# A change to a kernel

A Trainium2 kernel in raw Bass. Each change is traced through the code before it is run; then its result is given, and at the end why.

## The inputs

From the reference program:

~~~python
kernel_name = 'mk_vit_tower_d1_tok_img512_r4_0fbce1'
~~~

The reference program's inputs, by name, type and shape:

~~~text
x: float32 [16, 128, 60, 108]
L0_tok_W: float32 [128, 6272]
L0_tok_b: float32 [128]
L0_attn_qkv_w: float32 [384, 128]
L0_attn_qkv_b: float32 [384]
L0_attn_out_w: float32 [128, 128]
L0_attn_out_b: float32 [128]
L0_ffn_ln1_g: float32 [128]
L0_ffn_ln1_b: float32 [128]
L0_ffn_Wq: float32 [128, 128]
L0_ffn_bq: float32 [128]
L0_ffn_Wk: float32 [128, 128]
L0_ffn_bk: float32 [128]
L0_ffn_Wv: float32 [128, 128]
L0_ffn_bv: float32 [128]
L0_ffn_Wo: float32 [128, 128]
L0_ffn_bo: float32 [128]
L0_ffn_gate_W: float32 [128, 8]
L0_ffn_gate_b: float32 [8]
L0_ffn_W1: float32 [8, 128, 512]
L0_ffn_b1: float32 [8, 512]
L0_ffn_W2: float32 [8, 512, 128]
L0_ffn_b2: float32 [8, 128]
~~~

## The kernel

This version passes the check below. Parts that the changes do not touch are left out, as marked.

~~~python
from contextlib import ExitStack
import numpy as np
import concourse.bass as bass
from concourse import mybir
F32 = mybir.dt.float32
F32R = mybir.dt.float32r
BF16 = mybir.dt.bfloat16
U16 = mybir.dt.uint16
ALU = mybir.AluOpType
ACT = mybir.ActivationFunctionType
AX = mybir.AxisListType
B, C, HI, WI = 16, 128, 60, 108
KH, STRIDE, PAD = 7, 3, 3
HO, WO = (HI + 2 * PAD - KH) // STRIDE + 1, (WI + 2 * PAD - KH) // STRIDE + 1
TAPS = KH * KH
L = HO * WO
HL = L // 2
H, HD = 8, C // 8
KB = 120
NB = L // KB
GH = 4
NG = H // GH
ATT = 2
STEPS = 2 * NB
GROWS = GH * NB
TILES = 2 * GROWS
ONES_FROM = (0, 2, 6)
ONES = 2 * len(ONES_FROM)
AHEAD = 8
PER_STEP = 5
ROWS1_STEP = 10
PAIRS = ATT * NG * STEPS * 2
NP = 4
OUTS = ATT * NG * 2
E, FF = 8, 4 * C
FB = FF // C
EPS = 1e-5
SCALE = 1.0 / float(HD) ** 0.5
HROWS = HO // 2
XROWS = 37
XCOLS = (WI + 2 * PAD) // STRIDE
ROW0 = (0, 27)
BASE = (0, PAD)
CHUNKS = (((0, 11), (11, 10), (21, 10)), ((27, 11), (38, 11), (49, 11)))
CH = 3
CPI = 2 * CH
RAW_ROWS = 11
BIG_TAPS = 40
TERMS = ((0, 0), (0, 1), (1, 0), (1, 1), (0, 2), (2, 0))
SROWS = HD * len(TERMS)
MAXROW = C - 3
STACK_IN = 16 * len(TERMS)
def slot_uses():
    u = []
    for a in range(ATT):
        u += ["mean1", "var1", "q1", "k1", "v1"] if a == 1 else []
        u += [f"max{a}.{n}" for n in range(GROWS)] + [f"rows{a}0"]
        for g in range(NG):
            for s in range(STEPS):
                u += [f"s{a}{g}.{s}.{pair}" for pair in range(2)]
                if (g, s) == (0, ROWS1_STEP):
                    u += [f"rows{a}1"]
        u += [f"out{a}"]
    u += ["mean2", "var2"]
    for e in range(E):
        for f in range(FB):
            u += [f"h{e}.{f}"]
            if (e, f) == (0, 1):
                u += ["onehot", "weight"]
            if f == 2 and e + 1 < E:
                u += [f"mask{e + 1}"]
    return u + ["gw", "b2"]
T_INDEX = {name: n for n, name in enumerate(slot_uses())}
assert len(T_INDEX) % 2 == 0
T_PER = len(T_INDEX) // 2
def slot(use):
    return T_INDEX[use] % 2
def filled(i, use):
    return i * T_PER + (T_INDEX[use] // 2 + 1)
def before(i, use):
    return i * T_PER + T_INDEX[use] // 2
def pair_no(a, g, s, pair):
    return ((a * NG + g) * STEPS + s) * 2 + pair
LOADS = {
    "mean_w": [C, C], "ident": [C, C], "cos": [C, L], "sin": [C, L], "key": [KB, NB, E], "ones8": [E, C],
    "vecs": [C, 12], "b1": [C, E * FB], "q0": [C, C], "qp0": [C, C], "k0": [C, C], "kp0": [C, C], "v0": [C, C],
    "q1": [C, C], "k1": [C, C], "v1": [C, C], "bv0": [KB, C], "bv1": [KB, C],
    "o0": [C, NG, C], "o1": [C, NG, C], "gate_w": [C, E], "gate_b": [KB, NB, E],
    "w1": [C, E * FF], "w2": [C, E * FB, C], "b2": [E, C],
}
VEC = {n: k for k, n in enumerate(
    ["conv_b", "q0", "qp0", "k0", "kp0", "q1", "k1", "o0", "o1", "ln_g", "ln_b", "eps"])}
FILL = ({"split": 9, "tiles": 24, "rows0": 7, "rows1": TAPS},
        {"mean": 3, "var": 4, "split": 14, "tiles": 13, "rows0": 7, "rows1": TAPS})
PIECES = [(name, hf) for z in "qk" for hf in range(2) for name in (f"{z}0", f"{z}p0")] + [("v0", 0), ("v0", 1)]
EARLY = 2
HIGH_AT, MIDDLE_AT = 11, 15
def build(nc, x, w_conv, sel_rows, consts, out):
    with ExitStack() as ctx:
        def sb(name, shape, dt=F32):
            return ctx.enter_context(nc.sbuf_tensor(name, shape, dt))
        def psum(name, shape):
            return ctx.enter_context(nc.psum_tensor(name, shape, F32))
        def sem(name):
            return ctx.enter_context(nc.semaphore(name))
        T = [psum(f"T{s}", [128, 2, 512]) for s in range(2)]
        M = psum("M", [128, 2, 512])
        O = psum("O", [128, 512])
        CV = psum("CV", [128, 512])
        def halves(ap):
            return ap.rearrange("p (a b) -> p a b", a=2)
        def tv(use):
            return T[slot(use)][:, :, 0:HL]
        wch, wcl = sb("wch", [C, TAPS, C], F32R), sb("wcl", [C, TAPS, C], F32R)
        K = {name: sb(name, shape) for name, shape in LOADS.items()}
        selb = sb("selb", [E, E, C], BF16)
        def vec(name):
            return K["vecs"][:, VEC[name]:VEC[name] + 1]
        raw = [sb(f"raw{n}", [C, RAW_ROWS, WI]) for n in range(2)]
        xh = sb("xh", [C, XROWS, STRIDE, XCOLS], F32R)
        xl = sb("xl", [C, XROWS, STRIDE, XCOLS], F32R)
        hc, h1, nx = sb("hc", [C, L]), sb("h1", [C, L]), sb("nx", [C, L])
        xc, sq = sb("xc", [C, L]), sb("sq", [C, L])
        qk = sb("qk", [C, 2, L])
        parts = sb("parts", [C, 6, L], BF16)
        V = sb("V", [KB, NB, H, 32])
        rm2, rm = sb("rm2", [KB, GROWS, 2]), sb("rm", [KB, NG * GROWS])
        rmt, rmp = sb("rmt", [GROWS, KB]), sb("rmp", [GROWS, 3, KB], BF16)
        gt, gs = sb("gt", [KB, 6, NB, E]), sb("gs", [KB, 4, NB])
        onehotT, weightT = sb("onehotT", [E, L], BF16), sb("weightT", [E, L])
        P = [parts[:, 2 * n:2 * n + 2, :].rearrange("p a b -> p (a b)").bitcast(F32)[0:KB, :].rearrange(
            "p (j q) -> p j q", j=2) for n in range(3)] + [sq[0:KB, :].rearrange("p (j q) -> p j q", j=2)]
        xc0, sq0, nx0 = (parts[:, 2 * n:2 * n + 2, :].rearrange("p a b -> p (a b)").bitcast(F32) for n in range(3))
        big = sb("big", [128, H * 2 * L], BF16)
        stack = big[:, :].rearrange("p (s h n) -> p s h n", h=H, s=2)
        bigf = big[:, :].bitcast(F32)
        tok = bigf[:, 0:L]
        hid = [bigf[:, (1 + n) * L:(2 + n) * L] for n in range(3)]
        sel = bigf[:, 7 * L:8 * L]
        mask = [big[:, (10 + n) * L:(11 + n) * L] for n in range(2)]
        o_sb, sums = xc[:, 0:HL], xc[:, HL:L]
        on = [qk[:, g, :] for g in range(NG)]
        conv_w_loaded, consts_loaded = sem("conv_w_loaded"), sem("consts_loaded")
        weights_split, cleared = sem("weights_split"), sem("cleared")
        t_full, t_read = [sem(f"t_full{s}") for s in range(2)], [sem(f"t_read{s}") for s in range(2)]
        m_full, m_read = [sem(f"m_full{s}") for s in range(2)], [sem(f"m_read{s}") for s in range(2)]
        o_read = sem("o_read")
        conv_full, conv_read = sem("conv_full"), sem("conv_read")
        raw_in = [sem(f"raw_in{n}") for n in range(2)]
        x_high, x_split = sem("x_high"), sem("x_split")
        sq_ready, log_ready, rstd_ready, n_ready = sem("sq_ready"), sem("log_ready"), sem("rstd_ready"), sem("n_ready")
        stats_full, stats_read = sem("stats_full"), sem("stats_read")
        sq0_ready, rstd0_ready, n0_ready = sem("sq0_ready"), sem("rstd0_ready"), sem("n0_ready")
        piece_full, piece_read = sem("piece_full"), sem("piece_read")
        rope_ready = sem("rope_ready")
        high_ready, rest_ready, mid_ready, low_ready = (sem(f"{n}_ready") for n in ("high", "rest", "mid", "low"))
        ones_ready = sem("ones_ready")
        stacked = [sem(f"stacked{h}") for h in range(H)]
        rowmax_ready, rowmax_part, rowmax_in = sem("rowmax_ready"), sem("rowmax_part"), sem("rowmax_in")
        pv_done = sem("pv_done")
        sums_ready, inverse_ready, on_ready = sem("sums_ready"), sem("inverse_ready"), sem("on_ready")
        tok_ready = sem("tok_ready")
        gate_full, gate_read = sem("gate_full"), sem("gate_read")
        gate_step, gate_exp = sem("gate_step"), sem("gate_exp")
        down_done, acc_read = sem("down_done"), sem("acc_read")
        y_ready, stored = sem("y_ready"), sem("stored")
        held = {nc.vector.engine: sem("held_vector"), nc.gpsimd.engine: sem("held_gpsimd")}
        ALL_CONSTS = 16 * (len(LOADS) + 1)
        def hold(eng):
            eng.sem_inc(held[eng.engine], 1)
        def first(m):
            return isinstance(m, int) and m == 0
        def every_image(eng, body):
            body(0, True, True)
            with eng.Fori(1, B - 2) as i:
                body(i, True, True)
            body(B - 2, True, False)
            body(B - 1, False, False)
        block = ctx.enter_context(nc.Block())
        @block.sync
        def _(sp):
            def load_rows(m, half, chunks=range(CH)):
                for c in chunks:
                    row0, rows = CHUNKS[half][c]
                    n, b = CH * half + c, (CH * half + c) % 2
                    if not (isinstance(m, int) and CPI * m + n < 2):
                        sp.wait_ge(x_split, m * CPI + (n - 1))
                    sp.dma_start(raw[b][:, 0:rows, :], x[m, :, row0:row0 + rows, :]).then_inc(raw_in[b], 16)
            load_rows(0, 0)
            sp.dma_start(bigf[:, 0:BIG_TAPS * C].rearrange("p (t n) -> p t n", n=C),
                         w_conv[:, 0:BIG_TAPS, :]).then_inc(conv_w_loaded, 16)
            sp.dma_start(qk[:, :, :].rearrange("p a b -> p (a b)")[:, 0:(TAPS - BIG_TAPS) * C].rearrange(
                "p (t n) -> p t n", n=C), w_conv[:, BIG_TAPS:TAPS, :]).then_inc(conv_w_loaded, 16)
            for name in LOADS:
                sp.dma_start(K[name][:], consts[name]).then_inc(consts_loaded, 16)
            sp.dma_start(parts[:, :, :].rearrange("p a b -> p (a b)").bitcast(F32)[0:E, 0:E * C],
                         sel_rows).then_inc(consts_loaded, 16)
            load_rows(0, 1)
            load_rows(1, 0)
            def stack_heads(i, a):
                sp.wait_ge(low_ready, i * 2 * ATT + (2 * a + 2))
                for h in range(H):
                    if a == 0 and h == H - 2:
                        sp.wait_ge(stored, i * 16)
                    for r, (qp, kp) in enumerate(TERMS):
                        sp.dma_start(stack[HD * r:HD * (r + 1), :, h, :],
                                     parts[HD * h:HD * (h + 1), qp:4 + kp:3 + kp - qp, :]).then_inc(stacked[h], 16)
            def body(i, next_conv, load_ahead):
                if next_conv:
                    load_rows(i + 1, 1, range(CH - 1))
                sp.wait_ge(y_ready, i)
                stack_heads(i, 0)
                if next_conv:
                    load_rows(i + 1, 1, [CH - 1])
                if load_ahead:
                    load_rows(i + 2, 0, range(CH - 1))
                stack_heads(i, 1)
                if load_ahead:
                    load_rows(i + 2, 0, [CH - 1])
                sp.wait_ge(y_ready, i + 1)
                sp.dma_start(out[i], sel).then_inc(stored, 16)
            every_image(sp, body)
            sp.wait_ge(stored, B * 16)
        @block.tensor
        def _(pe):
            def mm(out_ap, lhsT, rhs, start=True, stop=True, **kw):
                return nc.tensor.matmul(out_ap, lhsT, rhs, start=start, stop=stop, skip_group_check=True, **kw)
            def project(i, use, w, src):
                pe.wait_ge(t_read[slot(use)], before(i, use))
                for hf in range(2):
                    last = mm(T[slot(use)][0:w.shape[-1], hf, 0:HL], w, src[:, hf * HL:(hf + 1) * HL])
                last.then_inc(t_full[slot(use)], 1)
            def conv_tap(m, half, tap):
                if tap == 0:
                    pe.wait_ge(x_split, m * CPI + CH * (half + 1))
                    pe.wait_ge(conv_read, m * 2 + half)
                kh, kw = divmod(tap, KH)
                r0 = BASE[half] + kh
                def window(t):
                    return t[:, r0:r0 + STRIDE * (HROWS - 1) + 1:STRIDE, kw % STRIDE, kw // STRIDE:kw // STRIDE + WO]
                acc = CV[:, 0:HL].rearrange("p (r w) -> p r w", w=WO)
                mm(acc, wch[:, tap, :], window(xh), start=(tap == 0), stop=False)
                mm(acc, wcl[:, tap, :], window(xh), start=False, stop=False)
                last = mm(acc, wch[:, tap, :], window(xl), start=False, stop=(tap == TAPS - 1))
                if tap == TAPS - 1:
                    last.then_inc(conv_full, 1)
            taps = []
            def fill(l, place, n=None):
                floor = TAPS if l == 0 else 0
                for _ in range(max(0, min(FILL[l][place] if n is None else n, len(taps) - floor))):
                    conv_tap(*taps.pop(0))
            def layernorm(i, l, src):
                project(i, f"mean{l}", K["mean_w"][:], src)
                if l == 1:
                    fill(l, "mean")
                pe.wait_ge(sq_ready, i * 2 + l)
                project(i, f"var{l}", K["mean_w"][:], sq[:])
                if l == 1:
                    fill(l, "var")
            def values(i):
                use = "v1"
                pe.wait_ge(t_read[slot(use)], before(i, use))
                for b in range(NB):
                    last = mm(T[slot(use)][0:KB, b // 3, (b % 3) * C:(b % 3 + 1) * C],
                              nx[:, b * KB:(b + 1) * KB], K["v1"][:])
                last.then_inc(t_full[slot(use)], 1)
            def first_mean(m):
                pe.wait_ge(conv_read, m * 2 + 2)
                for hf in range(2):
                    if not first(m):
                        pe.wait_ge(m_read[hf], m * ATT * TILES // 2)
                    last = mm(M[:, hf, 0:HL], K["mean_w"][:], hc[:, hf * HL:(hf + 1) * HL])
                last.then_inc(stats_full, 1)
            def first_variance(m):
                pe.wait_ge(sq0_ready, m + 1)
                for hf in range(2):
                    last = mm(M[:, hf, 0:HL], K["mean_w"][:], sq0[:, hf * HL:(hf + 1) * HL])
                last.then_inc(stats_full, 1)
            def piece(m, n):
                name, hf = PIECES[n]
                if n == 0:
                    pe.wait_ge(n0_ready, m + 1)
                    if not first(m):
                        pe.wait_ge(o_read, m * OUTS)
                pe.wait_ge(piece_read, m * len(PIECES) + n)
                if name == "v0":
                    for b in range(3):
                        t = (3 * hf + b) * KB
                        last = mm(O[0:KB, b * C:(b + 1) * C], nx0[:, t:t + KB], K["v0"][:])
                else:
                    last = mm(O[:, 0:HL], K[name][:], nx0[:, hf * HL:(hf + 1) * HL])
                last.then_inc(piece_full, 1)
            def scores_of(i, a, h, qb, hf, dst):
                return mm(dst[0:KB, hf, 0:HL], stack[0:MAXROW, 0, h, qb * KB:(qb + 1) * KB],
                          stack[0:MAXROW, 1, h, hf * HL:(hf + 1) * HL])
            def head_stacked(i, a, h):
                if a == 0 and h in ONES_FROM:
                    pe.wait_ge(ones_ready, i * ONES + 2 * (ONES_FROM.index(h) + 1))
                pe.wait_ge(stacked[h], i * ATT * STACK_IN + (a + 1) * STACK_IN)
            def max_pair(i, a, n):
                h, qb = divmod(n, NB)
                if qb == 0:
                    head_stacked(i, a, h)
                use = f"max{a}.{n}"
                pe.wait_ge(t_read[slot(use)], before(i, use))
                for hf in range(2):
                    last = scores_of(i, a, h, qb, hf, T[slot(use)])
                last.then_inc(t_full[slot(use)], 1)
            def max_tile(i, a, n):
                h, qb, hf = GH + n // (2 * NB), n // 2 % NB, n % 2
                if n % (2 * NB) == 0:
                    head_stacked(i, a, h)
                if a == 0 and n < 2:
                    pe.wait_ge(acc_read, i * E)
                    pe.wait_ge(stats_read, (i + 1) * 2)
                pe.wait_ge(m_read[hf], (i * ATT + a) * TILES // 2 + n // 2)
                scores_of(i, a, h, qb, hf, M).then_inc(m_full[hf], 1)
            def max_rows(i, a, g):
                use = f"rows{a}{g}"
                pe.wait_ge(t_read[slot(use)], before(i, use))
                if g == 0:
                    for n in range(GROWS - 2, GROWS):
                        pe.wait_ge(t_read[slot(f"max{a}.{n}")], filled(i, f"max{a}.{n}"))
                else:
                    pe.wait_ge(rowmax_ready, i * ATT + (a + 1))
                nc.tensor.transpose(T[slot(use)][0:GROWS, 0, 0:KB], rm[:, g * GROWS:(g + 1) * GROWS],
                                    K["ident"][0:KB, 0:KB]).then_inc(t_full[slot(use)], 1)
            def scores(i, a, g, s, pair):
                qh, kb = divmod(s, NB)
                if s == 0 and pair == 0:
                    pe.wait_ge(rowmax_in, i * ATT * NG * 48 + (a * NG + g + 1) * 48)
                use = f"s{a}{g}.{s}.{pair}"
                pe.wait_ge(t_read[slot(use)], before(i, use))
                for j in range(2):
                    h = GH * g + 2 * pair + j
                    last = mm(T[slot(use)][0:KB, j, 0:HL], stack[:, 1, h, kb * KB:(kb + 1) * KB],
                              stack[:, 0, h, qh * HL:(qh + 1) * HL])
                last.then_inc(t_full[slot(use)], 1)
            def weighted(i, a, g, s, n0=0, n1=HL):
                qh, kb = divmod(s, NB)
                if kb == 0:
                    pe.wait_ge(o_read, i * OUTS + ((a * NG + g) * 2 + qh))
                    if (a, g, qh) == (0, 0, 0):
                        pe.wait_ge(piece_read, (i + 1) * len(PIECES))
# ... lines 345 to 347 left out
                for j in range(GH):
                    last = mm(O[32 * j:32 * (j + 1), n0:n1], V[:, kb, GH * g + j, :],
                              P[pair_no(a, g, s, j // 2) % NP][:, j % 2, n0:n1], start=(kb == 0), stop=(kb == NB - 1),
                              tile_position=(0, 32 * j))
                    if j % 2 and n1 == HL:
                        last.then_inc(pv_done, 1)
            def attention(i, a, next_conv):
# ... lines 355 to 367 left out
                for s in range(STEPS):
                    for part in range(PER_STEP):
                        if part < 2:
                            scores(i, a, 0, s, part)
                        elif part == 2 and (s - 1) % NB == 0:
                            weighted(i, a, 0, s - 1)
                        elif part < 4 and s and (s - 1) % NB:
                            weighted(i, a, 0, s - 1, *((0, HL // 2), (HL // 2, HL))[part - 2])
                        if n < TILES:
                            max_tile(i, a, n)
# ... lines 378 to 387 left out
                weighted(i, a, 1, STEPS - 1)
                if a == 1 and next_conv:
                    first_mean(i + 1)
                use = f"out{a}"
                pe.wait_ge(t_read[slot(use)], before(i, use))
                pe.wait_ge(on_ready, i * OUTS + (a + 1) * NG * 2)
                for hf in range(2):
                    for g in range(NG):
                        last = mm(T[slot(use)][:, hf, 0:HL], K[f"o{a}"][:, g, :], on[g][:, hf * HL:(hf + 1) * HL],
                                  start=(g == 0), stop=(g == NG - 1))
                last.then_inc(t_full[slot(use)], 1)
            def down(i, n):
                e, f = divmod(n, FB)
                if f == 0:
                    pe.wait_ge(acc_read, i * E + e)
                    if e == 0:
                        pe.wait_ge(gate_read, i + 1)
                use = f"h{e}.{f}"
                pe.wait_ge(t_read[slot(use)], filled(i, use))
                for hf in range(2):
                    last = mm(M[:, hf, 0:HL], K["w2"][:, n, :], hid[n % 3][:, hf * HL:(hf + 1) * HL],
                              start=(f == 0), stop=(f == FB - 1))
                last.then_inc(down_done, 1)
            def gate_rows(i, use, src, step):
                pe.wait_ge(t_read[slot(use)], before(i, use))
                pe.wait_ge(gate_step, i * 8 + step)
                for b in range(NB):
                    last = nc.tensor.transpose(T[slot(use)][0:E, b // 3, (b % 3) * KB:(b % 3 + 1) * KB], src[:, b, :],
                                               K["ident"][0:KB, 0:KB])
                last.then_inc(t_full[slot(use)], 1)
            def experts(i, next_conv):
# ... lines 419 to 421 left out
                for hf in range(2):
                    pe.wait_ge(m_read[hf], (i + 1) * ATT * TILES // 2)
                for b in range(NB):
                    last = mm(M[0:KB, 0, b * E:(b + 1) * E], tok[:, b * KB:(b + 1) * KB], K["gate_w"][:])
                last.then_inc(gate_full, 1)
                for n in range(E * FB):
                    e, f = divmod(n, FB)
                    project(i, f"h{e}.{f}", K["w1"][:, n * C:(n + 1) * C], tok)
                    if n:
                        down(i, n - 1)
                    if next_conv and n + EARLY < len(PIECES):
                        piece(i + 1, n + EARLY)
                    if n == 1:
                        gate_rows(i, "onehot", gt[:, 4], 5)
                        gate_rows(i, "weight", gt[:, 5], 8)
                    if f == 2 and e + 1 < E:
                        use = f"mask{e + 1}"
                        pe.wait_ge(t_read[slot(use)], before(i, use))
# ... lines 440 to 447 left out
            def body(i, next_conv, load_ahead):
                taps[:] = [(i + 1, half, tap) for half in range(2) for tap in range(TAPS)] if next_conv else []
                attention(i, 0, next_conv)
                pe.wait_ge(t_read[slot("out0")], filled(i, "out0"))
                layernorm(i, 1, h1)
                pe.wait_ge(n_ready, i * 2 + 1)
                for use in ("q1", "k1"):
                    project(i, use, K[use][:], nx)
                values(i)
                attention(i, 1, next_conv)
                if next_conv:
                    first_variance(i + 1)
                pe.wait_ge(t_read[slot("out1")], filled(i, "out1"))
                layernorm(i, 2, xc)
                if next_conv:
                    for n in range(EARLY):
                        piece(i + 1, n)
                experts(i, next_conv)
            pe.wait_ge(weights_split, 3)
# ... lines 467 to 472 left out
            for n in range(len(PIECES)):
                piece(0, n)
            every_image(pe, body)
        @block.scalar
        def _(act):
            def evac_conv(m, half):
                act.wait_ge(conv_full, m * 2 + (half + 1))
                nc.scalar.activation(hc[:, half * HL:(half + 1) * HL], CV[:, 0:HL], ACT.Identity,
                                     bias=vec("conv_b")).then_inc(conv_read, 1)
            def layernorm(i, l):
                act.wait_ge(t_read[slot(f"mean{l}")], filled(i, f"mean{l}"))
                nc.scalar.activation(sq[:], xc[:], ACT.Square).then_inc(sq_ready, 1)
                use = f"var{l}"
                act.wait_ge(t_full[slot(use)], filled(i, use))
                nc.scalar.activation(halves(sq[:]), tv(use), ACT.Ln, bias=vec("eps")).then_inc(t_read[slot(use)], 1)
                act.wait_ge(t_read[slot(use)], filled(i, use))
                nc.scalar.activation(sq[:], sq[:], ACT.Exp, scale=-0.5).then_inc(rstd_ready, 1)
            def first_layernorm(m):
                act.wait_ge(stats_read, m * 2 + 1)
                nc.scalar.activation(sq0, xc0, ACT.Square).then_inc(sq0_ready, 1)
                act.wait_ge(stats_full, m * 2 + 2)
                nc.scalar.activation(halves(sq0), M[:, :, 0:HL], ACT.Ln, bias=vec("eps")).then_inc(stats_read, 1)
                act.wait_ge(stats_read, m * 2 + 2)
                nc.scalar.activation(sq0, sq0, ACT.Exp, scale=-0.5).then_inc(rstd0_ready, 1)
            def high(i, a):
                if a == 0:
                    act.wait_ge(rope_ready, i * 2 + 2)
                    act.wait_ge(piece_full, (i + 1) * len(PIECES))
                for z, name in enumerate(("q", "k")):
                    if a == 1:
                        use = f"{name}1"
                        act.wait_ge(t_full[slot(use)], filled(i, use))
                        nc.scalar.activation(halves(qk[:, z, :]), tv(use), ACT.Identity,
                                             bias=vec(use)).then_inc(t_read[slot(use)], 1)
                        act.wait_ge(t_read[slot(use)], filled(i, use))
                    nc.scalar.activation(parts[:, 3 * z, :], qk[:, z, :], ACT.Copy).then_inc(high_ready, 1)
            def middle(i, a):
                for z in range(2):
                    act.wait_ge(rest_ready, i * 2 * ATT + (2 * a + z + 1))
                    nc.scalar.activation(parts[:, 3 * z + 1, :], qk[:, z, :], ACT.Copy).then_inc(mid_ready, 1)
            def rows(i, a, g):
                use = f"rows{a}{g}"
                act.wait_ge(t_full[slot(use)], filled(i, use))
                nc.scalar.activation(rmt[:], T[slot(use)][0:GROWS, 0, 0:KB], ACT.Copy,
                                     scale=-1.0).then_inc(t_read[slot(use)], 1)
            def rows_in(i, a, g):
                act.wait_ge(ones_ready, (i + 1) * ONES)
                act.wait_ge(rowmax_part, i * 20 + (a * NG + g + 1) * 5)
                for part in range(3):
                    dst = stack[MAXROW + part:MAXROW + part + 1, 0, GH * g:GH * (g + 1), :]
                    act.dma_start(dst.rearrange("p h n -> p (h n)").rearrange("p (c q) -> p c q", q=KB), rmp[:, part, :]).then_inc(rowmax_in, 16)
            def exps(i, a, g, s):
                if g == 0 and s == 0:
                    for h in range(H):
                        act.wait_ge(stacked[h], i * ATT * STACK_IN + (a + 1) * STACK_IN)
                for pair in range(2):
                    n, use = pair_no(a, g, s, pair), f"s{a}{g}.{s}.{pair}"
                    act.wait_ge(pv_done, i * PAIRS + max(n - (NP - 1), 0))
                    act.wait_ge(t_full[slot(use)], filled(i, use))
                    nc.scalar.activation(P[n % NP][:, :, :], T[slot(use)][0:KB, :, 0:HL], ACT.Exp,
                                         scale=SCALE).then_inc(t_read[slot(use)], 1)
            def evac_out(i, k):
                act.wait_ge(pv_done, i * PAIRS + (k + 1) * 2 * NB)
                act.wait_ge(on_ready, i * OUTS + k)
                nc.scalar.activation(o_sb, O[:, 0:HL], ACT.Copy).then_inc(o_read, 1)
            def invert_sums(i, k):
                act.wait_ge(sums_ready, i * OUTS + (k + 1))
                nc.scalar.activation(sums, sums, ACT.Ln).then_inc(log_ready, 1)
                act.wait_ge(log_ready, i * OUTS + (k + 1))
                nc.scalar.activation(sums, sums, ACT.Exp, scale=-1.0).then_inc(inverse_ready, 1)
            def attention(i, a, next_conv):
                for g in range(NG):
                    k = (a * NG + g) * 2
                    if g == 0:
                        rows(i, a, 0)
                    rows_in(i, a, g)
                    for s in range(STEPS):
                        exps(i, a, g, s)
                        if s == 1 and g:
                            invert_sums(i, k - 1)
                        if s == NB:
                            evac_out(i, k)
                        if s == NB + 2:
                            invert_sums(i, k)
                        if g == 0 and s == ROWS1_STEP:
                            rows(i, a, 1)
                        if next_conv and (a, g, s) == (1, 1, 2):
                            evac_conv(i + 1, 1)
                    evac_out(i, k + 1)
                invert_sums(i, k + 1)
            def experts(i, next_conv):
# ... lines 564 to 567 left out
                for n in range(E * FB):
                    if next_conv and n == HIGH_AT:
                        high(i + 1, 0)
                    if next_conv and n == MIDDLE_AT:
                        middle(i + 1, 0)
                    e, f = divmod(n, FB)
# ... lines 574 to 578 left out
                    if n == 1:
                        for use, dst in (("onehot", onehotT), ("weight", weightT)):
                            act.wait_ge(t_full[slot(use)], filled(i, use))
                            nc.scalar.activation(halves(dst[:]), T[slot(use)][0:E, :, 0:HL],
                                                 ACT.Copy).then_inc(t_read[slot(use)], 1)
                    if f == 2 and e + 1 < E:
                        use = f"mask{e + 1}"
                        act.wait_ge(acc_read, i * E + e)
                        act.wait_ge(t_full[slot(use)], filled(i, use))
                        nc.scalar.activation(halves(mask[(e + 1) % 2]), tv(use), ACT.Copy).then_inc(t_read[slot(use)], 1)
            def body(i, next_conv, load_ahead):
                act.preload_act_table_set("natural_log_exp_and_others")
                attention(i, 0, next_conv)
                act.wait_ge(t_read[slot("out0")], filled(i, "out0"))
                if next_conv:
                    evac_conv(i + 1, 0)
                layernorm(i, 1)
                high(i, 1)
                middle(i, 1)
                attention(i, 1, next_conv)
                if next_conv:
                    first_layernorm(i + 1)
                layernorm(i, 2)
                experts(i, next_conv)
# ... lines 603 to 610 left out
        def _(dve):
# ... lines 612 to 624 left out
            def centre(i, l, src):
                use = f"mean{l}"
                dve.wait_ge(t_full[slot(use)], filled(i, use))
                nc.vector.tensor_tensor(halves(xc[:]), halves(src[:]), tv(use), ALU.subtract).then_inc(t_read[slot(use)], 1)
            def normalise(i, l):
                dve.wait_ge(rstd_ready, i * 2 + l)
                nc.vector.tensor_tensor(nx[:], xc[:], sq[:], ALU.mult).then_inc(n_ready, 1)
            def first_centre(m):
                dve.wait_ge(stats_full, m * 2 + 1)
                nc.vector.tensor_tensor(halves(xc0), halves(hc[:]), M[:, :, 0:HL], ALU.subtract).then_inc(stats_read, 1)
            def first_normalise(m):
                dve.wait_ge(rstd0_ready, m + 1)
                nc.vector.tensor_tensor(nx0, xc0, sq0, ALU.mult).then_inc(n0_ready, 1)
            def piece(m, n):
                name, hf = PIECES[n]
                at = slice(hf * HL, (hf + 1) * HL)
                if n == 0:
                    dve.wait_ge(n0_ready, m + 1)
                dve.wait_ge(piece_full, m * len(PIECES) + (n + 1))
                if name == "v0":
                    add_value_bias(0, hf, O[0:KB, 0:3 * C]).then_inc(piece_read, 1)
                    return
                z = "qk".index(name[0])
                if z == 1:
                    dve.wait_ge(rope_ready, m * 2 + 1)
                table, dst = ("sin", sq0) if "p" in name else ("cos", xc0)
                nc.vector.scalar_tensor_tensor(dst[:, at], O[:, 0:HL], vec(name), K[table][:, at],
                                               ALU.add, ALU.mult).then_inc(piece_read, 1)
                if n == 4 * z + 3:
                    dve.wait_ge(piece_read, m * len(PIECES) + (n + 1))
                    nc.vector.tensor_tensor(qk[:, z, :], xc0, sq0, ALU.add).then_inc(rope_ready, 1)
            def add_value_bias(a, bank, src):
                for b in range(3):
                    last = nc.vector.tensor_tensor(
                        V[:, 3 * bank + b, :, 0:HD], src[:, b * C:(b + 1) * C].rearrange("p (h d) -> p h d", d=HD),
                        K[f"bv{a}"][:, :].rearrange("p (h d) -> p h d", d=HD), ALU.add)
                return last
            def rest(i, a, z):
                n = i * 2 * ATT + (2 * a + z + 1)
                dve.wait_ge(high_ready, n)
                nc.vector.tensor_tensor(qk[:, z, :], qk[:, z, :], parts[:, 3 * z, :], ALU.subtract).then_inc(rest_ready, 1)
            def low(i, a, z):
                n = i * 2 * ATT + (2 * a + z + 1)
                dve.wait_ge(mid_ready, n)
                nc.vector.tensor_tensor(parts[:, 3 * z + 2, :], qk[:, z, :], parts[:, 3 * z + 1, :],
                                        ALU.subtract).then_inc(low_ready, 1)
            def values(i):
                use = "v1"
                dve.wait_ge(t_full[slot(use)], filled(i, use))
                for bank in range(2):
                    last = add_value_bias(1, bank, T[slot(use)][0:KB, bank, 0:3 * C])
                last.then_inc(t_read[slot(use)], 1)
            def reduce_pair(i, a, n):
                use = f"max{a}.{n}"
                dve.wait_ge(t_full[slot(use)], filled(i, use))
                nc.vector.tensor_reduce(rm[:, n:n + 1], T[slot(use)][0:KB, :, 0:HL], AX.XY,
                                        ALU.max).then_inc(t_read[slot(use)], 1)
            def reduce_tile(i, a, n):
                hf = n % 2
                dve.wait_ge(m_full[hf], (i * ATT + a) * TILES // 2 + (n // 2 + 1))
                nc.vector.tensor_reduce(rm2[:, n // 2, hf:hf + 1], M[0:KB, hf, 0:HL], AX.X, ALU.max).then_inc(m_read[hf], 1)
            def join_halves(i, a):
                for hf in range(2):
                    dve.wait_ge(m_read[hf], (i * ATT + (a + 1)) * TILES // 2)
                nc.vector.tensor_reduce(rm[:, GROWS:2 * GROWS], rm2[:], AX.X, ALU.max).then_inc(rowmax_ready, 1)
            def row_max_parts(i, a, g):
                use = f"rows{a}{g}"
                step = i * 20 + (a * NG + g) * 5
                dve.wait_ge(t_read[slot(use)], filled(i, use))
                for part in range(3):
                    nc.vector.tensor_copy(rmp[:, part, :], rmt[:]).then_inc(rowmax_part, 1)
                    if part < 2:
                        dve.wait_ge(rowmax_part, step + (2 * part + 1))
                        nc.vector.tensor_tensor(rmt[:], rmt[:], rmp[:, part, :], ALU.subtract).then_inc(rowmax_part, 1)
                        dve.wait_ge(rowmax_part, step + (2 * part + 2))
            def spread_sums(i, k):
                dve.wait_ge(o_read, i * OUTS + (k + 1))
                hold(dve)
                nc.vector.stream_shuffle(sums, o_sb, [HD + r % HD for r in range(32)]).then_inc(sums_ready, 1)
            def attention(i, a, next_conv):
                k = a * NG * 2
                for n in range(GROWS):
                    reduce_pair(i, a, n)
# ... lines 708 to 723 left out
                spread_sums(i, k + 1)
                if a == 0 and next_conv:
                    split_rows(i + 1, 1)
                spread_sums(i, k + 2)
                spread_sums(i, k + 3)
            def add_out(i, a, dst, residual):
                use = f"out{a}"
                dve.wait_ge(t_full[slot(use)], filled(i, use))
                nc.vector.scalar_tensor_tensor(halves(dst[:]), tv(use), vec(f"o{a}"), halves(residual[:]),
                                               ALU.add, ALU.add).then_inc(t_read[slot(use)], 1)
                dve.wait_ge(t_read[slot(use)], filled(i, use))
            def gate(i):
                def per_token(ap):
                    return ap.unsqueeze(2).to_broadcast([KB, NB, E])
                base = i * 8
                dve.wait_ge(gate_full, i + 1)
                nc.vector.tensor_tensor(gt[:, 0], M[0:KB, 0, 0:NB * E].rearrange("p (b e) -> p b e", e=E),
                                        K["gate_b"][:], ALU.add).then_inc(gate_read, 1)
                dve.wait_ge(gate_read, i + 1)
                nc.vector.tensor_reduce(gs[:, 0], gt[:, 0], AX.X, ALU.max).then_inc(gate_step, 1)
                dve.wait_ge(gate_step, base + 1)
                nc.vector.tensor_tensor(gt[:, 1], gt[:, 0], per_token(gs[:, 0]), ALU.subtract).then_inc(gate_step, 1)
                dve.wait_ge(gate_step, base + 2)
                nc.vector.scalar_tensor_tensor(gt[:, 3], gt[:, 1], 0.0, K["key"][:], ALU.is_ge, ALU.mult).then_inc(gate_step, 1)
                dve.wait_ge(gate_step, base + 3)
                nc.vector.tensor_reduce(gs[:, 1], gt[:, 3], AX.X, ALU.max).then_inc(gate_step, 1)
                dve.wait_ge(gate_step, base + 4)
                nc.vector.tensor_tensor(gt[:, 4], gt[:, 3], per_token(gs[:, 1]), ALU.is_equal).then_inc(gate_step, 1)
                dve.wait_ge(gate_exp, i + 1)
                nc.vector.tensor_reduce(gs[:, 2], gt[:, 2], AX.X, ALU.add).then_inc(gate_step, 1)
                dve.wait_ge(gate_step, base + 6)
                nc.vector.reciprocal(gs[:, 3], gs[:, 2]).then_inc(gate_step, 1)
                dve.wait_ge(gate_step, base + 7)
                nc.vector.tensor_tensor(gt[:, 5], gt[:, 4], per_token(gs[:, 3]), ALU.mult).then_inc(gate_step, 1)
            def take_expert(i, e):
                dve.wait_ge(down_done, i * E * FB + (e + 1) * FB)
                if e == 0:
                    dve.wait_ge(stored, i * 16)
                    nc.vector.tensor_copy(halves(sel), M[:, :, 0:HL]).then_inc(acc_read, 1)
                else:
                    use = f"mask{e}"
                    dve.wait_ge(t_read[slot(use)], filled(i, use))
                    dve.wait_ge(acc_read, i * E + e)
                    hold(dve)
                    nc.vector.copy_predicated(halves(sel), halves(mask[e % 2].bitcast(U16)),
                                              M[:, :, 0:HL]).then_inc(acc_read, 1)
            def finish(i):
                dve.wait_ge(acc_read, (i + 1) * E)
                for use, op in (("gw", ALU.mult), ("b2", ALU.add)):
                    dve.wait_ge(t_full[slot(use)], filled(i, use))
                    nc.vector.tensor_tensor(halves(sel), halves(sel), tv(use), op).then_inc(t_read[slot(use)], 1)
                    dve.wait_ge(t_read[slot(use)], filled(i, use))
                nc.vector.tensor_tensor(sel, sel, h1[:], ALU.add).then_inc(y_ready, 1)
            def body(i, next_conv, load_ahead):
                attention(i, 0, next_conv)
                add_out(i, 0, h1, hc)
                centre(i, 1, h1)
                normalise(i, 1)
                rest(i, 1, 0)
                rest(i, 1, 1)
                values(i)
                low(i, 1, 0)
                low(i, 1, 1)
                attention(i, 1, next_conv)
                if next_conv:
                    first_centre(i + 1)
                add_out(i, 1, xc, nx)
                centre(i, 2, xc)
                if next_conv:
                    first_normalise(i + 1)
                    piece(i + 1, 0)
                normalise(i, 2)
                if next_conv:
                    piece(i + 1, 1)
                gate(i)
                for e in range(E):
                    if next_conv:
                        for n in range(EARLY + FB * e, min(EARLY + FB * (e + 1), len(PIECES))):
                            piece(i + 1, n)
                    take_expert(i, e)
                    if next_conv and e == HIGH_AT // FB:
                        for z in range(2):
                            rest(i + 1, 0, z)
                    if next_conv and e == MIDDLE_AT // FB:
                        for z in range(2):
                            low(i + 1, 0, z)
                    if load_ahead and e == MIDDLE_AT // FB + 1:
                        split_rows(i + 2, 0)
                finish(i)
            dve.wait_ge(cleared, 3)
            split_rows(0, 0)
            dve.wait_ge(conv_w_loaded, 32)
            staged = ((slice(0, BIG_TAPS), bigf[:, 0:BIG_TAPS * C]),
                      (slice(BIG_TAPS, TAPS), qk[:, :, :].rearrange("p a b -> p (a b)")[:, 0:(TAPS - BIG_TAPS) * C]))
            for n, (t, src) in enumerate(staged):
                w = src.rearrange("p (t n) -> p t n", n=C)
                nc.vector.tensor_copy(wch[:, t, :], w)
            dve.wait_ge(consts_loaded, ALL_CONSTS)
            nc.vector.tensor_copy(selb[:], parts[:, :, :].rearrange("p a b -> p (a b)").bitcast(F32)[0:E, 0:E * C].rearrange(
                "p (e n) -> p e n", n=C)).then_inc(weights_split, 1)
            dve.wait_ge(weights_split, 1)
            for n, (t, src) in enumerate(staged):
                w = src.rearrange("p (t n) -> p t n", n=C)
                nc.vector.tensor_tensor(wcl[:, t, :], w, wch[:, t, :].bitcast(F32), ALU.subtract).then_inc(weights_split, 1)
            split_rows(0, 1)
            split_rows(1, 0)
            first_centre(0)
            first_normalise(0)
            for n in range(len(PIECES)):
                piece(0, n)
            for z in range(2):
                rest(0, 0, z)
            for z in range(2):
                low(0, 0, z)
            every_image(dve, body)
        @block.gpsimd
        def _(pool):
            nc.gpsimd.memset(xh[:, :, :, :].bitcast(F32), 0.0).then_inc(cleared, 1)
            nc.gpsimd.memset(xl[:, :, :, :].bitcast(F32), 0.0).then_inc(cleared, 1)
            nc.gpsimd.memset(V[:], 1.0).then_inc(cleared, 1)
            def body(i, next_conv, load_ahead):
                pool.wait_ge(weights_split, 3)
                pool.wait_ge(y_ready, i)
                for n, h0 in enumerate(ONES_FROM):
                    h1 = (ONES_FROM + (H,))[n + 1]
                    if h1 == H:
                        pool.wait_ge(stored, i * 16)
                    hold(pool)
                    nc.gpsimd.memset(stack[SROWS:C, 0, h0:h1, :], 0.0).then_inc(ones_ready, 1)
                    nc.gpsimd.memset(stack[SROWS:C, 1, h0:h1, :], 1.0).then_inc(ones_ready, 1)
                for k in range(OUTS):
                    g, qh = k // 2 % NG, k % 2
                    pool.wait_ge(inverse_ready, i * OUTS + (k + 1))
                    nc.gpsimd.tensor_tensor(on[g][:, qh * HL:(qh + 1) * HL], o_sb, sums, ALU.mult).then_inc(on_ready, 1)
            every_image(pool, body)
def layouts(p):
    n = np.arange(C)
    turned = np.where(n % 8 < 4, n + 4, n - 4)
    sign = np.where(n % 8 < 4, -1.0, 1.0).astype(np.float32)
    freq = (1.0 / np.float32(10000.0) ** (np.arange(0, HD, 2, dtype=np.float32) / np.float32(HD))).astype(np.float32)
    angle = freq[n % 8][:, None] * np.arange(L, dtype=np.float32)[None, :]
    def heads(w):
        r = np.zeros((C, NG, C), np.float32)
        for h in range(H):
            r[32 * (h % GH):32 * (h % GH) + HD, h // GH, :] = w[HD * h:HD * (h + 1), :]
        return r
    def rows(v):
        return np.broadcast_to(v, (KB, C))
    qkv, qkv_b = p["L0_attn_qkv_w"], p["L0_attn_qkv_b"]
    wq, wk, wv = (qkv[C * j:C * (j + 1)].T for j in range(3))
    bq, bk, bv = (qkv_b[C * j:C * (j + 1)] for j in range(3))
    vecs = [p["L0_tok_b"], bq, bq[turned], bk, bk[turned], p["L0_ffn_bq"], p["L0_ffn_bk"], p["L0_attn_out_b"],
            p["L0_ffn_bo"], p["L0_ffn_ln1_g"], p["L0_ffn_ln1_b"], np.full(C, EPS, np.float32)]
    consts = {
        "mean_w": np.full((C, C), 1.0 / C, np.float32), "ident": np.eye(C, dtype=np.float32),
        "cos": np.cos(angle).astype(np.float32), "sin": (np.sin(angle) * sign[:, None]).astype(np.float32),
        "key": np.broadcast_to(np.arange(E, 0, -1, dtype=np.float32), (KB, NB, E)),
        "ones8": np.ones((E, C), np.float32), "vecs": np.stack(vecs, 1),
        "b1": p["L0_ffn_b1"].reshape(E * FB, C).T,
        "q0": wq, "qp0": wq[:, turned], "k0": wk, "kp0": wk[:, turned], "v0": wv,
        "q1": p["L0_ffn_Wq"], "k1": p["L0_ffn_Wk"], "v1": p["L0_ffn_Wv"],
        "bv0": rows(bv), "bv1": rows(p["L0_ffn_bv"]),
        "o0": heads(p["L0_attn_out_w"].T), "o1": heads(p["L0_ffn_Wo"]),
        "gate_w": p["L0_ffn_gate_W"], "gate_b": np.broadcast_to(p["L0_ffn_gate_b"], (KB, NB, E)),
        "w1": p["L0_ffn_W1"].transpose(1, 0, 2).reshape(C, E * FF),
        "w2": p["L0_ffn_W2"].reshape(E * FB, C, C).transpose(1, 0, 2), "b2": p["L0_ffn_b2"],
    }
    w_conv = p["L0_tok_W"].reshape(C, C, TAPS).transpose(1, 2, 0)
    sel_rows = np.repeat(np.eye(E, dtype=np.float32), C, axis=1)
    return w_conv, sel_rows, consts
def kernel(**inputs):
    import concourse.bacc as _bacc
# ... lines 896 to 901 left out
    ap = {k: nc.dram_tensor(k, v.shape, mybir.dt.from_np(v.dtype), kind="ExternalInput").ap() for k, v in arrays.items()}
    out = nc.dram_tensor("out", (B, C, L), F32, kind="ExternalOutput").ap()
# ... lines 904 to 907 left out
~~~

## The check

Each version is built for the chip and then run in the instruction-level simulator with its race detector on. The run must end, and the outputs must be finite and agree with the reference within bounds. A version can fail by a data race, a semaphore race, a deadlock, NaN or inf, wrong values, a read of memory that it has not written, or a refusal by the build. The simulator fills memory that was never written with NaN and refuses most reads of bytes that still belong to an earlier tile.

## Change 1, to the kernel above

~~~diff
--- before.py
+++ after.py
@@ -24,6 +24,7 @@
 STEPS = 2 * NB
 GROWS = GH * NB
 TILES = 2 * GROWS
+SP_HEADS = 6
 ONES_FROM = (0, 2, 6)
 ONES = 2 * len(ONES_FROM)
 AHEAD = 8
@@ -93,7 +94,7 @@
 FILL = ({"split": 9, "tiles": 24, "rows0": 7, "rows1": TAPS},
         {"mean": 3, "var": 4, "split": 14, "tiles": 13, "rows0": 7, "rows1": TAPS})
 PIECES = [(name, hf) for z in "qk" for hf in range(2) for name in (f"{z}0", f"{z}p0")] + [("v0", 0), ("v0", 1)]
-EARLY = 2
+EARLY = 3
 HIGH_AT, MIDDLE_AT = 11, 15
 def build(nc, x, w_conv, sel_rows, consts, out):
     with ExitStack() as ctx:
@@ -176,6 +177,14 @@
                 body(i, True, True)
             body(B - 2, True, False)
             body(B - 1, False, False)
+        def stack_heads(eng, i, a, heads):
+            eng.wait_ge(low_ready, i * 2 * ATT + (2 * a + 2))
+            if eng.engine in held:
+                hold(eng)
+            for h in heads:
+                for r, (qp, kp) in enumerate(TERMS):
+                    eng.dma_start(stack[HD * r:HD * (r + 1), :, h, :],
+                                  parts[HD * h:HD * (h + 1), qp:4 + kp:3 + kp - qp, :]).then_inc(stacked[h], 16)
         block = ctx.enter_context(nc.Block())
         @block.sync
         def _(sp):
@@ -197,24 +206,16 @@
                          sel_rows).then_inc(consts_loaded, 16)
             load_rows(0, 1)
             load_rows(1, 0)
-            def stack_heads(i, a):
-                sp.wait_ge(low_ready, i * 2 * ATT + (2 * a + 2))
-                for h in range(H):
-                    if a == 0 and h == H - 2:
-                        sp.wait_ge(stored, i * 16)
-                    for r, (qp, kp) in enumerate(TERMS):
-                        sp.dma_start(stack[HD * r:HD * (r + 1), :, h, :],
-                                     parts[HD * h:HD * (h + 1), qp:4 + kp:3 + kp - qp, :]).then_inc(stacked[h], 16)
             def body(i, next_conv, load_ahead):
                 if next_conv:
                     load_rows(i + 1, 1, range(CH - 1))
                 sp.wait_ge(y_ready, i)
-                stack_heads(i, 0)
+                stack_heads(sp, i, 0, range(SP_HEADS))
                 if next_conv:
                     load_rows(i + 1, 1, [CH - 1])
                 if load_ahead:
                     load_rows(i + 2, 0, range(CH - 1))
-                stack_heads(i, 1)
+                stack_heads(sp, i, 1, range(SP_HEADS))
                 if load_ahead:
                     load_rows(i + 2, 0, [CH - 1])
                 sp.wait_ge(y_ready, i + 1)
@@ -517,10 +518,11 @@
                                      scale=-1.0).then_inc(t_read[slot(use)], 1)
             def rows_in(i, a, g):
                 act.wait_ge(ones_ready, (i + 1) * ONES)
-                act.wait_ge(rowmax_part, i * 20 + (a * NG + g + 1) * 5)
                 for part in range(3):
+                    act.wait_ge(rowmax_part, i * 20 + (a * NG + g) * 5 + (2 * part + 1))
                     dst = stack[MAXROW + part:MAXROW + part + 1, 0, GH * g:GH * (g + 1), :]
-                    act.dma_start(dst.rearrange("p h n -> p (h n)").rearrange("p (c q) -> p c q", q=KB), rmp[:, part, :]).then_inc(rowmax_in, 16)
+                    act.dma_start(dst.rearrange("p h n -> p (h n)").rearrange("p (c q) -> p c q", q=KB),
+                                  rmp[:, part, :]).then_inc(rowmax_in, 16)
             def exps(i, a, g, s):
                 if g == 0 and s == 0:
                     for h in range(H):
@@ -851,7 +853,10 @@
                     hold(pool)
                     nc.gpsimd.memset(stack[SROWS:C, 0, h0:h1, :], 0.0).then_inc(ones_ready, 1)
                     nc.gpsimd.memset(stack[SROWS:C, 1, h0:h1, :], 1.0).then_inc(ones_ready, 1)
+                stack_heads(pool, i, 0, range(SP_HEADS, H))
                 for k in range(OUTS):
+                    if k == OUTS // 2:
+                        stack_heads(pool, i, 1, range(SP_HEADS, H))
                     g, qh = k // 2 % NG, k % 2
                     pool.wait_ge(inverse_ready, i * OUTS + (k + 1))
                     nc.gpsimd.tensor_tensor(on[g][:, qh * HL:(qh + 1) * HL], o_sb, sums, ALU.mult).then_inc(on_ready, 1)
~~~

### Trace

1. The diff, hunk by hunk.
   - `SP_HEADS = 6`: a new module constant.
   - `EARLY = 2` becomes `EARLY = 3`: the piece indices on the tensor and vector queues, semaphores `piece_full` and `piece_read`, PSUM tile `O`.
   - Shared `stack_heads(eng, i, a, heads)`: reads `parts`, writes `stack`, increments `stacked[h]`, adds a `hold` for engines in `held`.
   - Sync: the local `stack_heads` goes, its `stored` wait with it; heads 0 to 5 remain there.
   - `rows_in`: one wait on `rowmax_part` becomes three, one per part.
   - Gpsimd: heads 6 and 7 are issued from its queue, for a=0 after the memsets, for a=1 at `k == OUTS // 2`.

2. Sizes. HO = 59//3+1 = 20, WO = 107//3+1 = 36, L = 720, HL = 360. `PIECES` has 4 entries for q, 4 for k and 2 for v: 10. FB = 4, E = 8, OUTS = 8, TERMS = 6, STACK_IN = 96.

3. Heads 6 and 7, and the removed `sp.wait_ge(stored, i * 16)`. Does anything now write `sel` too early? `stack` is s, h, n in `big`, so s=1, h=6,7 occupies 14L to 16L in bf16. `sel` is `bigf[:, 7 * L:8 * L]`, the same bytes. The sync queue's heads end at s=1, h=5, which is 13L to 14L, below `sel`. Gpsimd passes `if h1 == H: pool.wait_ge(stored, i * 16)` in its third memset trip, before `stack_heads(pool, i, 0, ...)`. Its queue issues in order, so the wait that went is replaced.

4. `tok`, `hid` and `mask` also alias `stack`. Gpsimd waits `y_ready, i` before its memsets, and sync keeps `sp.wait_ge(y_ready, i)`. Both are past the previous image's last reads. The memsets write rows 96 to 127 (SROWS = 96) and the DMAs rows 0 to 95: disjoint partitions.

5. `parts` as source on the gpsimd queue. The wait is `low_ready >= 4i + 2a + 2`, both z of that attention. `low` waits `mid_ready`, which ScalarE raises after `rest_ready`, itself after `high_ready`, so all six planes are written. The first overwriters are the exponentials into `P`; `exps` first waits on all H semaphores `stacked[h]` at (g, s) = (0, 0). Heads 6 and 7 still bring 6 × 16 = 96 each. The Trainium skill's DMA page says a SWDGE transfer's 16 engines each post one and only the full count means landed; the waits ask for the full 96.

6. The a=1 call at k=4. Could old readers of heads 6 and 7 still run? The second `low_ready` pair follows `add_out(i, 0, ...)`, which waits for `t_full` of `out0`, issued by TensorE after every a=0 score matmul. Could it block gpsimd circularly? The k=4 multiply needs `inverse_ready` of a=1, later than `low_ready`; the k=0 to 3 multiplies are already issued. No cycle arises. `hold` only increments `held`, which no printed line waits on.

7. `rows_in`. `row_max_parts` increments in the order copy 0 (+1), subtract (+2), copy 1 (+3), subtract (+4), copy 2 (+5), each followed by a wait before the next except the last. The new wait `... + (2 * part + 1)` asks 1, 3, 5, which are exactly the copies' counts. The last still reaches 5, so a later `rows` overwriting `rmt` remains behind all readers. Destination rows 125 to 127 are outside `stack[0:MAXROW]`, which the maxima read, and `ones_ready` is waited first. Total 48 per group is unchanged.

8. `EARLY = 3` on TensorE. After `layernorm(i, 2, xc)`, `for n in range(EARLY): piece(i + 1, n)` now issues pieces 0, 1, 2. Inside `experts`, `if next_conv and n + EARLY < len(PIECES): piece(i + 1, n + EARLY)` gives 3 at n=0 up to 9 at n=6. All ten are covered, once each. Each has `pe.wait_ge(piece_read, m * len(PIECES) + n)`.

9. `EARLY = 3` on VectorE. Its early pieces are not a loop over `EARLY`: the body writes `piece(i + 1, 0)` after `first_normalise(i + 1)`, and `piece(i + 1, 1)` after `normalise(i, 2)`. The loop then runs `range(EARLY + FB * e, min(EARLY + FB * (e + 1), len(PIECES)))`: with e=0, 3 to 6; with e=1, 7 to 9; from e=2 empty. With the old value, e=0 gave 2 to 5 and e=1 gave 6 to 9. Who consumes piece 2 now? The whole VectorE body is printed and has no such call. Its left-out `attention` lines were written for the kernel in which e=0 already consumed piece 2, and the change does not touch them, so they cannot supply it without having double counted before.

10. Run by numbers, i=0, m=1. The prologue `for n in range(len(PIECES)): piece(0, n)` on both engines leaves `piece_full` = 10 and `piece_read` = 10.
   - TensorE piece 0 waits `piece_read >= 10`, then `piece_full` = 11. VectorE piece 0: `piece_read` = 11.
   - TensorE piece 1 waits 11, `piece_full` = 12. VectorE piece 1: `piece_read` = 12.
   - TensorE piece 2 waits 12, met; `piece_full` = 13. Nothing on VectorE answers it.
   - TensorE goes into `experts`, issues the gate matmuls, then at n=0 `project` for `h0.0`, and `piece(1, 3)`, which waits `piece_read >= 13`.
   - VectorE runs `gate(0)`, then e=0, first n=3: `dve.wait_ge(piece_full, m * len(PIECES) + (n + 1))`, that is 14.

11. Can either wait be met? `piece_read` stands at 12, and its increments are in the VectorE `piece`, all behind the wait for 14. `piece_full` stands at 13, and its next increment is the matmul of TensorE piece 3, behind the wait for 13. Each queue is stopped in order at its wait. ScalarE reads `piece_full` only in `high` and never raises either count in printed lines; its left-out `experts` lines belong to the kernel in which ten VectorE reads per image already made up the count of ten.

12. Does anything fail before that point? Image 0 passes its whole attention through the new gpsimd DMAs and the new `rowmax_part` waits, closed in steps 3 to 7. At image 0 the staged convolution weights reach 10240 bf16 elements, beyond 14L = 10080, inside heads 6 of s=1; gpsimd waits `weights_split, 3` first. Piece 2's early write of `O` follows the read of piece 1 by its own wait. Nothing stale is read, since VectorE never gets to piece 3.

13. Weighing. The moved heads and finer row-maximum waits are ordered. The raised `EARLY` is followed by the two loops but not by the two literal calls on VectorE, so piece 2 of image 1 is never read out. TensorE at 13 against 12 and VectorE at 14 against 13 wait on each other on every schedule. The forecast is a hang in image 0's expert phase.

Verdict before the run: it deadlocks (chance of passing: 3 in 100).

### Result

The version deadlocked.

~~~text
DeadlockException: Deadlock detected!
simulate(): machine quiescent with 22 timeline(s) still parked — deadlock:
  Core 0: PE waits for DVE, DVE waits for PE.
  The program has branches, so an instruction said to be still to come may never run.
  Core 0: PE is stuck at I-2271 (Matmult, kernel.py:228): piece_read (Sem129) is 12 and must be >= 13. DVE I-10996 (TensorScalarPtr, kernel.py:653) would add 1, but DVE is stuck at it; 24 more instructions would add to it.
  Core 0: DVE is stuck at I-10996 (TensorScalar
~~~

## Trying a fix

Step 9 found this and step 10 counted it: PE is parked in `piece(1, 3)`, `piece_read` 12 against 13, and the adder named is the stuck DVE instruction I-10996. The DVE line is cut. VectorE needs a read of piece 2 before `gate(i)`.

~~~diff
--- before.py
+++ after.py
@@ -797,5 +797,6 @@
                 normalise(i, 2)
                 if next_conv:
-                    piece(i + 1, 1)
+                    for n in range(1, EARLY):
+                        piece(i + 1, n)
                 gate(i)
                 for e in range(E):
~~~

VectorE now reads pieces 1 and 2 before `gate(i)`, then 3 to 6 and 7 to 9, so both queues cover ten in the same order. Piece 2 writes only the second half of `xc0`, which `first_normalise` has finished reading. PE reaches piece 6 at n=3, before VectorE needs `down(3)`. The remaining risk is a fault in the gpsimd stacking or the split `rowmax_part` waits, hidden by the hang; the printed orderings support both. Chance of passing: 88 in 100.

The patched version passed the check.

The run confirms that a VectorE read of piece 2 ends the hang; the patched version was not run on a chip. The patch cures the fault and gives up nothing of the change. "before `gate(i)`" is stricter than the code: VectorE's read has to precede its piece 3, and a place just after `gate(i)` would meet that too. The literal `piece(i + 1, 0)` still assumes `EARLY` of at least 1. No run tested the gpsimd stacking or the split waits alone.

## Why change 1 failed

The deciding rule is in the code: each queue stops at an unmet wait, so where each handshake waits for the count of all earlier answers, as `piece` does, one issued on one side needs its answer on the other before the next one is asked for. Before the change, `EARLY = 2` agreed with VectorE's two literal calls, and with the loops of both queues starting from `EARLY` that kept the counts paired. A chip would hang too (not run); the Trainium skill's page on debugging hangs names unsatisfiable semaphore waits as a cause.

The trace in hindsight. Steps 9 to 11 decided it and hold. Steps 9 and 11 reasoned about left-out `attention` and `experts` lines from the passing kernel's counts; the results bear that out for `piece_read`.

The patched version keeps heads 6 and 7 on the gpsimd queue and the split `rowmax_part` waits, and it passes with them, so the doubts closed in steps 3 to 7 are settled for the simulator only. The trace named no second fault, and none showed.

To carry over. When a constant that sets how many handshakes run early is changed, expand every use on both engines into an index list, literal calls included, and confirm that each produced index is consumed once and in the same order.
